# A change to a kernel

A Trainium2 kernel in Tile for eight cores. Each change is traced through the code before it is run; then its result is given, and at the end why.

## The inputs

From the reference program:

~~~python
kernel_name = 'mk_recurrent_d1_jaxref_r8_50cd53'
~~~

The reference program's inputs, by name, type and shape, before any split over the cores:

~~~text
L0_attn_hidden_states: bfloat16 [8, 512, 128]
L0_attn_Wq: bfloat16 [256, 128]
L0_attn_bq: bfloat16 [256]
L0_attn_Wk: bfloat16 [256, 128]
L0_attn_bk: bfloat16 [256]
L0_attn_Wv: bfloat16 [256, 128]
L0_attn_bv: bfloat16 [256]
L0_attn_Wo: bfloat16 [128, 256]
L0_attn_bo: bfloat16 [128]
L0_ffn_wq: bfloat16 [128, 128]
L0_ffn_wk: bfloat16 [128, 128]
L0_ffn_wv: bfloat16 [128, 128]
L0_ffn_wp: bfloat16 [128, 128]
L0_ffn_wo: bfloat16 [128, 128]
L0_ffn_ln1_g: bfloat16 [128]
L0_ffn_ln1_b: bfloat16 [128]
L0_ffn_ln2_g: bfloat16 [128]
L0_ffn_ln2_b: bfloat16 [128]
L0_ffn_sel_w: bfloat16 [128, 32]
L0_ffn_keys: bfloat16 [32, 128, 128]
L0_ffn_values: bfloat16 [32, 128, 128]
~~~

## The kernel

This version passes the check below. Lines that stand in the diff are not repeated here, as marked.

~~~python
import numpy as np
import concourse.bass as bass
import concourse.tile as tile
from concourse import mybir
F32 = mybir.dt.float32
F16 = mybir.dt.float16
BF16 = mybir.dt.bfloat16
ALU = mybir.AluOpType
AF = mybir.ActivationFunctionType
AX = mybir.AxisListType
S, D, H, E = 512, 128, 16, 32
NF = 59
NKEEP = 54
R_Q = 2 * NF
R_M = R_Q + 8
SHIFT = 70.0
R_OK = 1e33
def input_shard_spec():
    return {"L0_attn_hidden_states": (("core_a", "core_b", "hbm"), None, None)}
def _tables():
    f = 1.0 / 10000.0 ** (np.arange(0, D, 2, dtype=np.float64) / D)
    low = f[NKEEP:]
    n = NF - NKEEP
    lo2, hi2 = low[-1] ** 2, low[0] ** 2
    th = np.cos((2 * np.arange(n) + 1) * np.pi / (2 * n))
    nodes2 = (lo2 + hi2) / 2 + (hi2 - lo2) / 2 * th
    nodes = np.sqrt(nodes2)
    L = np.ones((n, len(low)))
    for a in range(n):
        for c in range(n):
            if c != a:
                L[a] *= (low**2 - nodes2[c]) / (nodes2[a] - nodes2[c])
    fr = np.concatenate([f[:NKEEP], nodes])
    csin = np.zeros((NF, 64))
    ccos = np.zeros((NF, 64))
    csin[:NKEEP, :NKEEP] = ccos[:NKEEP, :NKEEP] = np.eye(NKEEP)
    ccos[NKEEP:, NKEEP:] = L
    csin[NKEEP:, NKEEP:] = L * low[None, :] / nodes[:, None]
    mg = np.zeros((128, 2, 128))
    mg[:64, 0, :NF] = csin.T
    mg[64:, 0, NF:R_Q] = ccos.T
    mg[64:, 1, :NF] = ccos.T
    mg[:64, 1, NF:R_Q] = -csin.T
    ident_q = np.zeros((128, 2, 128))
    for g in range(4):
        for d in range(8):
            ident_q[32 * g + d, 0, R_Q + d] = 1.0
    tok = (4 * np.arange(128)[None, :] + np.arange(4)[:, None]).reshape(-1)
    ang = fr[:, None] * tok[None, :]
    phi = np.zeros((128, S))
    phi[:NF], phi[NF:R_Q] = np.sin(ang), np.cos(ang)
    phi[R_M] = 1.0
    rc = np.zeros((128, S))
    rs = np.zeros((128, S))
    rc[:NF] = rc[NF:R_Q] = np.cos(ang)
    rs[:NF] = rs[NF:R_Q] = np.sin(ang)
    rc[R_Q : R_Q + 8] = 1.0
    rot = np.concatenate([np.stack([rc[:, 256 * h : 256 * h + 256], rs[:, 256 * h : 256 * h + 256]], 1) for h in (0, 1)], 1)
    return mg, ident_q, phi, rot
def kernel(tc, ins, outs):
    nc = tc.nc
    out = outs[0]
    mg, ident_q, phi, rot_np = _tables()
    mgf = mg.reshape(128, 256)
    mg_hi = mgf.astype(np.float16)
    mg_lo = (mgf - mg_hi.astype(np.float64)).astype(np.float16)
    c_16 = nc.inline_tensor(
        np.concatenate([np.eye(128), mg_hi, mg_lo, ident_q.reshape(128, 256)], axis=1).astype(np.float16), name="c_16"
    )
    c_id32 = nc.inline_tensor(np.eye(128).astype(np.float32), name="c_id32")
    c_rot = nc.inline_tensor(rot_np.astype(np.float32).reshape(128, 1024), name="c_rot")
    c_phi = nc.inline_tensor(phi.astype(np.float16), name="c_phi")
    A = lambda n: ins["L0_attn_" + n]
    W = lambda n: ins["L0_ffn_" + n]
    v, s, g, t = nc.vector, nc.scalar, nc.gpsimd, nc.tensor
    sc8 = float(1.0 / np.sqrt(8.0))
    sc128 = float(1.0 / np.sqrt(128.0))
    with (
        tc.sbuf_pool(name="const", bufs=1) as cp,
        tc.sbuf_pool(name="work", bufs=3) as wk,
        tc.sbuf_pool(name="pbuf", bufs=4) as pb,
# ... lines 82 to 87 stand in the diff
        nc.sync.dma_start(out=x[:], in_=A("hidden_states").rearrange("o (p f) d -> p (o f) d", f=4))
        wraw = {n: cp.tile([128, 128], BF16, name="raw_" + n) for n in ("wq", "wk", "wp", "wv", "wo")}
        s.dma_start(out=wraw["wp"][:], in_=W("wp")[:, :])
        c16 = cp.tile([128, 896], F16, name="c16")
        s.dma_start(out=c16[:], in_=c_16[:, :])
        id16 = c16[:, 0:128]
        for n in ("wk", "wq"):
            s.dma_start(out=wraw[n][:], in_=W(n)[:, :])
        vecs = cp.tile([128, 4], BF16, name="vecs")
        ld = nc.sync.dma_start
        for k, n in enumerate(("ln1_g", "ln1_b")):
            ld(out=vecs[:, k : k + 1], in_=W(n).rearrange("(p o) -> p o", o=1))
        id32t = cp.tile([128, 128], F32, name="id32")
        id32 = id32t[:]
        ld(out=id32, in_=c_id32[:, :])
        kst = [cp.tile([128, 4, S], F16, name=f"kst{q}") for q in range(4)]
        aw = cp.tile([128, 3, 2, 128], BF16, name="aw")
        for k, n in enumerate(("Wq", "Wk")):
            ld(out=aw[:, k], in_=A(n).rearrange("(h p) d -> p h d", h=2))
        abq = cp.tile([128, 2, 2], BF16, name="abq")
        ld(out=abq[:, 0, :], in_=A("bq").rearrange("(h p) -> p h", h=2))
        ld(out=kst[0][:], in_=c_phi[:, :].unsqueeze(1).to_broadcast([128, 4, S]))
        rot = cp.tile([128, 2, 2, 256], F32, name="rot")
        rv = c_rot[:, :].rearrange("p (h a b) -> p h a b", h=2, a=2)
        ld(out=rot[:, 0], in_=rv[:, 0])
        ld(out=wraw["wv"][:], in_=W("wv")[:, :])
        ld(out=aw[:, 2], in_=A("Wv").rearrange("(h p) d -> p h d", h=2))
        awo = cp.tile([128, 2, 128], BF16, name="awo")
        ld(out=awo[:], in_=A("Wo").rearrange("d (h e) -> d h e", h=2))
# ... lines 117 to 135 stand in the diff
            v.bn_stats(st6[:, b, :], x[:, b, :])
        for b in range(4):
            v.bn_aggr(mv[:, b, :], st6[:, b, :])
        r12 = cp.tile([128, 2, 4], F32, name="r12")
        s.activation(r12[:, 1, :], mv[:, :, 1], AF.Ln, bias=epst[:, 1:2], scale=1.0 + 1e-5)
# ... lines 141 to 258 stand in the diff
            v.reciprocal(rc_[:], sm)
            v.tensor_mul(
                acc[:, 2 * hf : 2 * hf + 2, 4 * q : 4 * q + 4, :], pv[:, :, :, 0:8],
                rc_[:].unsqueeze(3).to_broadcast([128, 2, 4, 8]),
            )
        def unsafe(hf):
            mx = wk.tile([128, 1], F32, name="mx")
            v.tensor_reduce(mx[:], sums[:, hf].rearrange("p q k -> p (q k)"), axis=AX.X, op=ALU.max)
            ps = psa.tile([1, 128], F32, name="mx_ps", tag="a")
            mc_ = wk.tile([128, 1], F32, name="mc_")
            v.tensor_scalar(mc_[:], mx[:], R_OK, None, op0=ALU.is_ge)
            t.transpose(ps[:], mc_[:], id32)
            fl = cp.tile([1, 1], mybir.dt.int32, name=f"fl{hf}")
            v.tensor_reduce(fl[:], ps[:], axis=AX.X, op=ALU.max)
            return fl
        def exact_if(hf, fl):
            flag = nc.values_load(fl[0:1, 0:1], min_val=0, max_val=1, skip_runtime_bounds_check_because="is_ge gives 0 or 1")
            with tc.If(flag > 0):
                for q in range(4):
                    with tc.For_i(0, 4, 1) as j:
                        uh = wk.tile([128, 256], F16, name="uh")
                        kh = wk.tile([128, S], F16, name="kh")
                        vh = wk.tile([128, 4, 9], F16, name="vh")
                        v.tensor_copy(uh[0:R_M], U[q][0:R_M, hf, bass.ds(j, 1), :].rearrange("p o i -> p (o i)"))
                        v.tensor_copy(kh[:], kst[q][:, bass.ds(j, 1), :].rearrange("p o i -> p (o i)"))
                        v.tensor_copy(vh[:], vaug[:, :, bass.ds(4 * q + j, 1), :].rearrange("p b o d -> p b (o d)"))
                        negm = wk.tile([128, 2], F32, name="negx")
                        for b in range(2):
                            ps = psa.tile([128, S], F32, name="sx_ps", tag="a")
                            t.matmul(ps[:], uh[0:R_M, 128 * b : 128 * (b + 1)], kh[0:R_M, :], start=True, stop=True)
                            v.tensor_reduce(negm[:, b : b + 1], ps[:], axis=AX.X, op=ALU.max, negate=True)
                        ps = psa.tile([2, 128], F32, name="mx2_ps", tag="a")
                        t.transpose(ps[:], negm[:], id32)
                        mt = wk.tile([2, 128], F16, name="mtx")
                        v.tensor_copy(mt[:], ps[:])
                        nc.sync.dma_start(out=uh[R_M : R_M + 1, :].rearrange("o (b p) -> o b p", b=2), in_=mt[:])
                        ps = pst.tile([128, 4, 256], F32, name="stx_ps", tag="st")
                        for jb in range(4):
                            t.matmul(ps[:, jb, :], kh[0 : R_M + 1, 128 * jb : 128 * (jb + 1)], uh[0 : R_M + 1, :], start=True, stop=True)
                        pt = pb.tile([128, 4, 256], BF16, name="ptx", tag="pt")
                        s.activation(pt[:], ps[:], AF.Exp, scale=sc8)
                        pv = psm.tile([128, 2, 9], F32, name="pvx", tag="m")
                        for b in range(2):
                            for jb in range(4):
                                t.matmul(pv[:, b, :], pt[:, jb, 128 * b : 128 * (b + 1)], vh[:, jb, :], start=jb == 0, stop=jb == 3)
                        rc_ = wk.tile([128, 2, 1], F32, name="rcx")
                        v.reciprocal(rc_[:], pv[:, :, 8:9])
# ... lines 306 to 319 stand in the diff
            for h in range(2):
                t.matmul(ps[:, 128:129], aw[:, 1, h, :], abq[:, 0, h : h + 1], start=h == 0, stop=h == 1)
            mc = cp.tile([128, 128], F16, name="mc")
# ... lines 323 to 339 stand in the diff
            ncw = cp.tile([128, 128], F16, name="ncw")
            s.activation(ncw[:], ps[:], AF.Copy)
            ps = psm.tile([1, 128], F32, name="bo_ps", tag="m")
            for h in range(2):
                t.matmul(ps[:], abq[:, 1, h : h + 1], wot[:, h, :], start=h == 0, stop=False)
# ... lines 345 to 356 stand in the diff
            for c in range(2):
                ps = pst.tile([128, 2, S], F32, name="sc_ps", tag="st")
                for k in range(2):
                    b = 2 * c + k
                    t.matmul(ps[:, k, :], tt[:, 128 * b : 128 * (b + 1)], xnt[:], start=True, stop=True)
                nmc = wk.tile([128, 2], F32, name="nmc")
                v.tensor_reduce(nmc[:], ps[:], axis=AX.X, op=ALU.max, negate=True)
                v.tensor_scalar(nm[:, 2 * c : 2 * c + 2], nmc[:], sc128, None, op0=ALU.mult)
# ... lines 365 to 370 stand in the diff
                for k in range(2):
# ... lines 372 to 382 stand in the diff
        src = cp.tile([128, 4, 128], F32, name="src")
        gbc = [cp.tile([128, E, 256], F16, name=f"gbc{hf}") for hf in range(2)]
        x2 = [cp.tile([128, 256], F16, name=f"x2_{hf}") for hf in range(2)]
        gds = [nc.dram_tensor(f"gd{hf}", [E, 256], F16, kind="Internal") for hf in range(2)]
        def project(hf):
            bs = slice(2 * hf, 2 * hf + 2)
            ps = psa.tile([128, 256], F16, name="at_ps", tag="a")
            for b in range(2):
# ... lines 391 to 400 stand in the diff
                v.bn_stats(st2[:, b, :], src[:, 2 * hf + b, :])
            for b in range(2):
                v.bn_aggr(mv2[:, b, :], st2[:, b, :])
# ... lines 404 to 409 stand in the diff
            ps = psa.tile([128, 256], F32, name="z2_ps", tag="a")
# ... lines 411 to 421 stand in the diff
            top = wk.tile([128, 2, 8], F32, name="top")
            for b in range(2):
                v.max(top[:, b, :], lg[:, b, :])
            v.tensor_scalar(ex[:], ex[:], 1.0, None, op0=ALU.add)
            v.reciprocal(ex[:], ex[:])
# ... lines 427 to 432 stand in the diff
            gt = wk.tile([E, 256], F16, name="gt")
            v.tensor_copy(gt[:], gt_ps[:])
            gd = gds[hf]
            nc.sync.dma_start(out=gd[:, :], in_=gt[:])
            for q in range(4):
# ... lines 438 to 465 stand in the diff
            v.tensor_scalar(sg_[:], ff[:], -80.0, None, op0=ALU.max)
            s.activation(sg_[:], sg_[:], AF.Exp, scale=-1.0)
            v.tensor_mul(ff[:], ff[:], sout[:, bs])
            v.tensor_scalar(sg_[:], sg_[:], 1.0, None, op0=ALU.add)
# ... lines 470 to 519 stand in the diff
            for hf in range(2):
                inc = cc.remote_dma_broadcast_einops(every[hf][:], mine[hf][:], remote_sem=cc.sems[hf], repeat="R p f -> S p R f")
                cc.wait_inc(cc.sems[hf], inc, acquire=[every[hf][:]])
                nc.sync.dma_start(
                    out=ov[:, :, 2 * hf : 2 * hf + 2, :].rearrange("p r f d -> p r (f d)"), in_=every[hf][:]
                )
~~~

## The check

Each version is built for the chip and then run in the instruction-level simulator with its race detector on. The run must end, and the outputs must be finite and agree with the reference within bounds. A version can fail by a data race, a semaphore race, a deadlock, NaN or inf, wrong values, a read of memory that it has not written, or a refusal by the build. The simulator fills memory that was never written with NaN and refuses most reads of bytes that still belong to an earlier tile. Tile gives a tile its slot at its first write; tiles of one tag take their slots in the order in which the code first writes them, while other ready work may be reordered; a deadlock over slots is found when the kernel is built.

## Change 1, to the kernel above

~~~diff
--- before.py
+++ after.py
@@ -82,6 +82,7 @@
         tc.psum_pool(name="ps_a", bufs=2) as psa,
         tc.psum_pool(name="ps_st", bufs=2) as pst,
         tc.psum_pool(name="ps_m", bufs=2) as psm,
+        tc.manual_schedule(engines={mybir.EngineType.PE, mybir.EngineType.DVE, mybir.EngineType.Activation, mybir.EngineType.Pool}),
     ):
         s.preload_act_table_set("natural_log_exp_and_others")
         x = cp.tile([128, 4, 128], BF16, name="x")
@@ -117,19 +118,24 @@
         ld(out=abq[:, 1, :], in_=A("bv").rearrange("(h p) -> p h", h=2))
         abo = cp.tile([1, 128], BF16, name="abo")
         ld(out=abo[:], in_=A("bo").rearrange("(o d) -> o d", o=1))
-        wpsp = cp.tile([128, 4, 4, 32], BF16, name="wpsp")
-        v.memset(wpsp[:], 0.0)
-        v.tensor_copy(wpsp[:, :, :, 0:8], wraw["wp"][:].rearrange("p (t g d) -> p t g d", t=4, g=4))
-        wsp = cp.tile([128, 4, 4, 32], F16, name="wsp")
-        g.memset(wsp[:], 0.0)
-        g.tensor_copy(wsp[:, :, :, 0:8], wraw["wq"][:].rearrange("p (t g d) -> p t g d", t=4, g=4))
         epst = cp.tile([128, 2], F32, name="epst")
         v.memset(epst[:, 0:1], 1e-5)
         v.memset(epst[:, 1:2], 1e-10)
+        wpsp = cp.tile([128, 4, 4, 32], BF16, name="wpsp")
+        v.memset(wpsp[:], 0.0)
+        wsp = cp.tile([128, 4, 4, 32], F16, name="wsp")
+        g.memset(wsp[:], 0.0)
         ones = cp.tile([1, 128], BF16, name="ones")
         g.memset(ones[:], 1.0)
         vaug = cp.tile([128, 4, H, 9], F16, name="vaug")
         g.memset(vaug[:], 1.0)
+        w16 = cp.tile([128, 3, 128], F16, name="w16")
+        idb = cp.tile([128, 128], BF16, name="idb")
+        vecf = cp.tile([128, 4], F32, name="vecf")
+        g.tensor_copy(wpsp[:, :, :, 0:8], wraw["wp"][:].rearrange("p (t g d) -> p t g d", t=4, g=4))
+        g.tensor_copy(w16[:, 0, :], wraw["wk"][:])
+        g.tensor_copy(wsp[:, :, :, 0:8], wraw["wq"][:].rearrange("p (t g d) -> p t g d", t=4, g=4))
+        g.tensor_copy(idb[:], id16)
         st6 = wk.tile([128, 4, 6], F32, name="st6")
         mv = cp.tile([128, 4, 2], F32, name="mv")
         for b in range(4):
@@ -141,118 +147,128 @@
         s.activation(r12[:, 0, :], mv[:, :, 1], AF.Ln, bias=epst[:, 0:1])
         s.activation(r12[:], r12[:], AF.Exp, scale=-0.5)
         wg = cp.tile([128, 4, 2, 128], F16, name="wg")
-        for q in range(4):
-            ps = psm.tile([128, 256], F32, name="wg_ps", tag="m")
+        wgp = []
+        def wg_mm(q):
+            ps = (psa if q < 2 else psm).tile([128, 256], F32, name="wg_ps", tag="a" if q < 2 else "m")
             w = wpsp[:, q].rearrange("p g d -> p (g d)")
             t.matmul(ps[:], w, c16[:, 128:384], start=True, stop=False)
             t.matmul(ps[:], w, c16[:, 384:640], start=False, stop=True)
-            v.tensor_add(wg[:, q].rearrange("p a c -> p (a c)"), ps[:], c16[:, 640:896])
+            wgp.append(ps)
+        def wg_add(q):
+            v.tensor_add(wg[:, q].rearrange("p a c -> p (a c)"), wgp[q][:], c16[:, 640:896])
+        wg_mm(0)
+        wg_mm(1)
         z = cp.tile([128, 4, 128], F32, name="z")
-        xn = cp.tile([128, 4, 128], F32, name="xn")
         xn16 = cp.tile([128, 4, 128], F16, name="xn16")
+        nmr = cp.tile([128, 4], F32, name="nmr")
+        zt_ps = psm.tile([128, S], F32, name="zt_ps", tag="m")
         for b in range(4):
             v.tensor_scalar(z[:, b, :], x[:, b, :], mv[:, b, 0:1], r12[:, 1, b : b + 1], op0=ALU.subtract, op1=ALU.mult)
-        vecf = cp.tile([128, 4], F32, name="vecf")
+            t.transpose(zt_ps[:, 128 * b : 128 * (b + 1)], z[:, b, :], id32)
         v.tensor_copy(vecf[:, 0:2], vecs[:, 0:2])
-        zt_ps = psa.tile([128, S], F32, name="zt_ps", tag="a")
-        for b in range(4):
-            t.transpose(zt_ps[:, 128 * b : 128 * (b + 1)], z[:, b, :], id32)
+        v.scalar_tensor_tensor(nmr[:], mv[:, :, 0], -1.0, r12[:, 0, :], op0=ALU.mult, op1=ALU.mult)
         x1h = cp.tile([128, S], F16, name="x1h")
         x1f = cp.tile([128, S], F32, name="x1f")
         x1l = cp.tile([128, S], F16, name="x1l")
+        wg_add(0)
         s.activation(x1h[:], zt_ps[:], AF.Identity, scale=vecf[:, 0:1], bias=vecf[:, 1:2])
         v.tensor_scalar(x1f[:], zt_ps[:], vecf[:, 0:1], vecf[:, 1:2], op0=ALU.mult, op1=ALU.add)
         v.tensor_sub(x1l[:], x1f[:], x1h[:])
-        nmr = cp.tile([128, 4], F32, name="nmr")
-        v.scalar_tensor_tensor(nmr[:], mv[:, :, 0], -1.0, r12[:, 0, :], op0=ALU.mult, op1=ALU.mult)
+        wg_add(1)
         for b in range(4):
             s.activation(xn16[:, b, :], x[:, b, :], AF.Identity, scale=r12[:, 0, b : b + 1], bias=nmr[:, b : b + 1])
-        w16 = cp.tile([128, 3, 128], F16, name="w16")
-        g.tensor_copy(w16[:, 0, :], wraw["wk"][:])
-        g.tensor_copy(w16[:, 1, :], wraw["wv"][:])
-        kt_ps = psm.tile([128, S], F32, name="kt_ps", tag="m")
-        t.matmul(kt_ps[:], w16[:, 0, :], x1h[:], start=True, stop=False)
-        t.matmul(kt_ps[:], w16[:, 0, :], x1l[:], start=False, stop=True)
         kt = cp.tile([128, S], F16, name="kt")
-        s.activation(kt[:], kt_ps[:], AF.Copy)
+        qt = [cp.tile([128, S], F16, name=f"qt{q}") for q in range(4)]
+        selw = cp.tile([128, E], BF16, name="selw")
+        sel16 = cp.tile([128, E], F16, name="sel16")
         def k_rows(q):
             for j in range(4):
                 h = 4 * q + j
                 ld(out=kst[q][R_Q : R_Q + 8, j, :], in_=kt[8 * h : 8 * h + 8, :])
-        def load_rest():
-            for q in range(1, 4):
-                ld(out=kst[q][:], in_=c_phi[:, :].unsqueeze(1).to_broadcast([128, 4, S]))
-                k_rows(q)
-            ld(out=rot[:, 1], in_=rv[:, 1])
-            for k, n in enumerate(("ln2_g", "ln2_b")):
-                ld(out=vecs[:, 2 + k : 3 + k], in_=W(n).rearrange("(p o) -> p o", o=1))
-            ld(out=selw[:], in_=W("sel_w")[:, :])
-            ld(out=wraw["wo"][:], in_=W("wo")[:, :])
-            v.tensor_copy(vecf[:, 2:4], vecs[:, 2:4])
-            g.tensor_copy(w16[:, 2, :], wraw["wo"][:])
-            g.tensor_copy(sel16[:], selw[:])
-        selw = cp.tile([128, E], BF16, name="selw")
-        sel16 = cp.tile([128, E], F16, name="sel16")
-        k_rows(0)
-        qt = [cp.tile([128, S], F16, name=f"qt{q}") for q in range(4)]
-        for q in range(4):
+        def q_proj(q, eng):
             ps = psm.tile([128, S], F32, name="q_ps", tag="m")
             w = wsp[:, q].rearrange("p g d -> p (g d)")
             t.matmul(ps[:], w, x1h[:], start=True, stop=False)
             t.matmul(ps[:], w, x1l[:], start=False, stop=True)
-            s.activation(qt[q][:], ps[:], AF.Copy)
-        v_ps = psm.tile([128, 4, 128], F32, name="v_ps", tag="m")
-        for b in range(4):
-            t.matmul(v_ps[:, b, :], x1h[:, 128 * b : 128 * (b + 1)], w16[:, 1, :], start=True, stop=True)
-        s.activation(vaug[:, :, :, 0:8], v_ps[:].rearrange("p b (h d) -> p b h d", d=8), AF.Copy)
+            if eng is s:
+                s.activation(qt[q][:], ps[:], AF.Copy)
+            else:
+                v.tensor_copy(qt[q][:], ps[:])
+        kt_ps = psa.tile([128, S], F32, name="kt_ps", tag="a")
+        t.matmul(kt_ps[:], w16[:, 0, :], x1h[:], start=True, stop=False)
+        t.matmul(kt_ps[:], w16[:, 0, :], x1l[:], start=False, stop=True)
+        q_proj(0, v)
+        s.activation(kt[:], kt_ps[:], AF.Copy)
+        k_rows(0)
+        for q in range(1, 4):
+            ld(out=kst[q][:], in_=c_phi[:, :].unsqueeze(1).to_broadcast([128, 4, S]))
+            k_rows(q)
+        ld(out=rot[:, 1], in_=rv[:, 1])
+        for k, n in enumerate(("ln2_g", "ln2_b")):
+            ld(out=vecs[:, 2 + k : 3 + k], in_=W(n).rearrange("(p o) -> p o", o=1))
+        ld(out=selw[:], in_=W("sel_w")[:, :])
+        ld(out=wraw["wo"][:], in_=W("wo")[:, :])
         acc = cp.tile([128, 4, H, 8], F16, name="acc")
         sums = cp.tile([128, 2, 4, 8], F32, name="sums")
         U = [cp.tile([128, 2, 4, 256], F16, name=f"U{q}") for q in range(4)]
-        def build_u(hf, q):
+        xn = cp.tile([128, 4, 128], F32, name="xn")
+        unit = lambda n: (n // 16, n % 16 // 4, n % 4)
+        ST, PT, NEGM, PV = {}, {}, {}, {}
+        def build_u(n):
+            hf, q, j = unit(n)
             cols = slice(256 * hf, 256 * hf + 256)
-            for j in range(4):
-                rows = slice(32 * j, 32 * j + 8)
-                gp = psa.tile([128, 2, 256], F32, name="g_ps", tag="a")
-                t.matmul(gp[:, 0, :], wg[rows, q, 0, :], qt[q][rows, cols], start=True, stop=True)
-                t.matmul(gp[:, 1, :], wg[rows, q, 1, :], qt[q][rows, cols], start=True, stop=True)
-                cs = wk.tile([128, 2, 256], F32, name="cs")
-                v.tensor_mul(cs[:], gp[:], rot[:, hf])
-                g.tensor_add(U[q][:, hf, j, :], cs[:, 0, :], cs[:, 1, :])
-        def sample_max(hf, q):
-            negm = wk.tile([128, 2, 2, 2], F32, name="negm")
-            for jj in range(2):
-                ps = psa.tile([128, 4, 128], F32, name="ss_ps", tag="a")
-                for k in range(4):
-                    j, b = 2 * jj + k // 2, k % 2
-                    t.matmul(
-                        ps[:, k, :], U[q][0:R_M, hf, j, 128 * b : 128 * (b + 1)], kst[q][0:R_M, j, 0:128],
-                        start=True, stop=True,
-                    )
-                v.tensor_reduce(negm[:, jj].rearrange("p a b -> p (a b)"), ps[:], axis=AX.X, op=ALU.max, negate=True)
+            rows = slice(32 * j, 32 * j + 8)
+            gp = psa.tile([128, 2, 256], F32, name="g_ps", tag="a")
+            t.matmul(gp[:, 0, :], wg[rows, q, 0, :], qt[q][rows, cols], start=True, stop=True)
+            t.matmul(gp[:, 1, :], wg[rows, q, 1, :], qt[q][rows, cols], start=True, stop=True)
+            cs = wk.tile([128, 2, 256], F32, name="cs")
+            v.tensor_mul(cs[:], gp[:], rot[:, hf])
+            g.tensor_add(U[q][:, hf, j, :], cs[:, 0, :], cs[:, 1, :])
+        def sample(n):
+            hf, q, j1 = unit(n)
+            jj = j1 // 2
+            if jj == 0:
+                NEGM[n // 4] = wk.tile([128, 2, 2, 2], F32, name="negm")
+            negm = NEGM[n // 4]
+            ps = psa.tile([128, 4, 128], F32, name="ss_ps", tag="a")
+            for k in range(4):
+                j, b = 2 * jj + k // 2, k % 2
+                t.matmul(
+                    ps[:, k, :], U[q][0:R_M, hf, j, 128 * b : 128 * (b + 1)], kst[q][0:R_M, j, 0:128],
+                    start=True, stop=True,
+                )
+            v.tensor_reduce(negm[:, jj].rearrange("p a b -> p (a b)"), ps[:], axis=AX.X, op=ALU.max, negate=True)
+        def max_row(n):
+            hf, q, _ = unit(n)
             ps = psa.tile([8, 128], F32, name="mt_ps", tag="a")
-            t.transpose(ps[:], negm[:].rearrange("p c a b -> p (c a b)"), id32)
+            t.transpose(ps[:], NEGM[n // 4][:].rearrange("p c a b -> p (c a b)"), id32)
             mt = wk.tile([8, 128], F16, name="mt")
             v.tensor_scalar(mt[:], ps[:], -SHIFT / sc8, None, op0=ALU.add)
-            nc.sync.dma_start(
-                out=U[q][R_M : R_M + 1, hf].rearrange("o h (b p) -> o (h b) p", b=2), in_=mt[:]
-            )
-        def attend(hf, q):
-            pv = psm.tile([128, 2, 4, 9], F32, name="pv", tag="m")
-            for j in range(4):
-                ps = pst.tile([128, 4, 256], F32, name="st_ps", tag="st")
+            ld(out=U[q][R_M : R_M + 1, hf].rearrange("o h (b p) -> o (h b) p", b=2), in_=mt[:])
+        def scores(n):
+            hf, q, j = unit(n)
+            ps = pst.tile([128, 4, 256], F32, name="st_ps", tag="st")
+            for jb in range(4):
+                t.matmul(
+                    ps[:, jb, :], kst[q][0 : R_M + 1, j, 128 * jb : 128 * (jb + 1)], U[q][0 : R_M + 1, hf, j, :],
+                    start=True, stop=True,
+                )
+            PT[n] = pb.tile([128, 4, 256], BF16, name="pt")
+            s.activation(PT[n][:], ps[:], AF.Exp, scale=sc8)
+        def values(n):
+            hf, q, j = unit(n)
+            if j == 0:
+                PV[n // 4] = psm.tile([128, 2, 4, 9], F32, name="pv", tag="m")
+            pv = PV[n // 4]
+            for b in range(2):
                 for jb in range(4):
                     t.matmul(
-                        ps[:, jb, :], kst[q][0 : R_M + 1, j, 128 * jb : 128 * (jb + 1)], U[q][0 : R_M + 1, hf, j, :],
-                        start=True, stop=True,
+                        pv[:, b, j, :], PT[n][:, jb, 128 * b : 128 * (b + 1)], vaug[:, jb, 4 * q + j, :],
+                        start=jb == 0, stop=jb == 3,
                     )
-                pt = pb.tile([128, 4, 256], BF16, name="pt")
-                s.activation(pt[:], ps[:], AF.Exp, scale=sc8)
-                for b in range(2):
-                    for jb in range(4):
-                        t.matmul(
-                            pv[:, b, j, :], pt[:, jb, 128 * b : 128 * (b + 1)], vaug[:, jb, 4 * q + j, :],
-                            start=jb == 0, stop=jb == 3,
-                        )
+        def normalize(n):
+            hf, q, _ = unit(n)
+            pv = PV[n // 4]
             sm = sums[:, hf, q, :].rearrange("p (b h) -> p b h", b=2)
             v.tensor_copy(sm, pv[:, :, :, 8])
             rc_ = wk.tile([128, 2, 4], F32, name="rc")
@@ -306,14 +322,16 @@
                         ah = wk.tile([128, 2, 8], F16, name="ah")
                         v.tensor_mul(ah[:], pv[:, :, 0:8], rc_[:].to_broadcast([128, 2, 8]))
                         v.tensor_copy(acc[:, 2 * hf : 2 * hf + 2, bass.ds(4 * q + j, 1), :].rearrange("p b o d -> p b (o d)"), ah[:])
-                project(hf)
+                for _ in project(hf):
+                    pass
         sout = cp.tile([128, 4, 128], F32, name="sout")
         def complex_attention():
-            xt_ps = psa.tile([128, S], F16, name="xt_ps", tag="a")
+            xt_ps = psm.tile([128, S], F16, name="xt_ps", tag="m")
             for b in range(4):
                 t.transpose(xt_ps[:, 128 * b : 128 * (b + 1)], xn16[:, b, :], id16)
             xnt = cp.tile([128, S], F16, name="xnt")
             s.activation(xnt[:], xt_ps[:], AF.Copy)
+            yield
             ps = psm.tile([128, 132], F32, name="mc_ps", tag="m")
             for h in range(2):
                 t.matmul(ps[:, 0:128], aw[:, 0, h, :], aw[:, 1, h, :], start=h == 0, stop=h == 1)
@@ -323,17 +341,18 @@
             s.activation(mc[:], ps[:, 0:128], AF.Copy)
             cb = cp.tile([128, 1], F32, name="cb")
             s.activation(cb[:], ps[:, 128:129], AF.Copy)
+            yield
             ps = psm.tile([128, S], F32, name="tt_ps", tag="m")
             t.matmul(ps[:], mc[:], xnt[:], start=True, stop=True)
             tt = cp.tile([128, S], F16, name="tt")
             s.activation(tt[:], ps[:], AF.Identity, bias=cb[:, 0:1])
-            idb = cp.tile([128, 128], BF16, name="idb")
-            g.tensor_copy(idb[:], id16)
+            yield
             ps = psm.tile([128, 2, 128], BF16, name="wot_ps", tag="m")
             for h in range(2):
                 t.transpose(ps[:, h, :], awo[:, h, :], idb[:])
             wot = cp.tile([128, 2, 128], BF16, name="wot")
             s.activation(wot[:], ps[:], AF.Copy)
+            yield
             ps = psm.tile([128, 128], F32, name="nc_ps", tag="m")
             for h in range(2):
                 t.matmul(ps[:], aw[:, 2, h, :], wot[:, h, :], start=h == 0, stop=h == 1)
@@ -345,12 +364,14 @@
             t.matmul(ps[:], ones[0:1, 0:1], abo[:], start=False, stop=True)
             bor = cp.tile([1, 128], F16, name="bor")
             s.activation(bor[:], ps[:], AF.Copy)
+            yield
             ps = psm.tile([128, 4, 128], F32, name="vo_ps", tag="m")
             for b in range(4):
                 t.matmul(ps[:, b, :], xnt[:, 128 * b : 128 * (b + 1)], ncw[:], start=True, stop=False)
                 t.matmul(ps[:, b, :], ones[:], bor[:], start=False, stop=True)
             vo = cp.tile([128, 4, 128], F16, name="vo")
             s.activation(vo[:], ps[:], AF.Copy)
+            yield
             nm = cp.tile([128, 4], F32, name="nm")
             csum = cp.tile([128, 4], F32, name="csum")
             pc = cp.tile([128, 4, S], BF16, name="pc")
@@ -365,6 +386,7 @@
                 for k in range(2):
                     b = 2 * c + k
                     s.activation(pc[:, b, :], ps[:, k, :], AF.Exp, scale=sc128, bias=nm[:, b : b + 1], accum_out=csum[:, b : b + 1])
+                yield
             pct = cp.tile([128, 4, S], BF16, name="pct")
             for jj in range(2):
                 ps = psm.tile([128, 2, S], BF16, name="pct_ps", tag="m")
@@ -372,11 +394,13 @@
                     for b in range(4):
                         jb = 2 * jj + k
                         t.transpose(ps[:, k, 128 * b : 128 * (b + 1)], pc[:, b, 128 * jb : 128 * (jb + 1)], idb[:])
-                v.tensor_copy(pct[:, 2 * jj : 2 * jj + 2, :], ps[:])
+                (s.copy if jj else v.tensor_copy)(pct[:, 2 * jj : 2 * jj + 2, :], ps[:])
+                yield
             ps = psm.tile([128, 4, 128], F32, name="so_ps", tag="m")
             for b in range(4):
                 for jb in range(4):
                     t.matmul(ps[:, b, :], pct[:, jb, 128 * b : 128 * (b + 1)], vo[:, jb, :], start=jb == 0, stop=jb == 3)
+            yield
             rs_ = cp.tile([128, 4], F32, name="rs_")
             v.reciprocal(rs_[:], csum[:])
             v.tensor_mul(sout[:], ps[:], rs_[:].unsqueeze(2).to_broadcast([128, 4, 128]))
@@ -391,10 +415,12 @@
                 t.transpose(ps[:, 128 * b : 128 * (b + 1)], acc[:, 2 * hf + b].rearrange("p h d -> p (h d)"), id16)
             at = wk.tile([128, 256], F16, name="at")
             v.tensor_copy(at[:], ps[:])
+            yield
             ps = psa.tile([128, 2, 128], F32, name="wo_ps", tag="a")
             for b in range(2):
                 t.matmul(ps[:, b, :], at[:, 128 * b : 128 * (b + 1)], w16[:, 2, :], start=True, stop=True)
             v.tensor_add(src[:, bs], ps[:], xn[:, bs])
+            yield
             st2 = wk.tile([128, 2, 6], F32, name="st2")
             mv2 = wk.tile([128, 2, 2], F32, name="mv2")
             for b in range(2):
@@ -404,6 +430,7 @@
             r3 = wk.tile([128, 2], F32, name="r3")
             s.activation(r3[:], mv2[:, :, 1], AF.Ln, bias=epst[:, 0:1])
             s.activation(r3[:], r3[:], AF.Exp, scale=-0.5)
+            yield
             z2 = wk.tile([128, 2, 128], F32, name="z2")
             for b in range(2):
                 v.tensor_scalar(z2[:, b, :], src[:, 2 * hf + b, :], mv2[:, b, 0:1], r3[:, b : b + 1], op0=ALU.subtract, op1=ALU.mult)
@@ -411,11 +438,13 @@
             for b in range(2):
                 t.transpose(ps[:, 128 * b : 128 * (b + 1)], z2[:, b, :], id32)
             v.tensor_scalar(x2[hf][:], ps[:], vecf[:, 2:3], vecf[:, 3:4], op0=ALU.mult, op1=ALU.add)
+            yield
             lg_ps = psa.tile([128, 2, E], F32, name="lg_ps", tag="a")
             for b in range(2):
                 t.matmul(lg_ps[:, b, :], x2[hf][:, 128 * b : 128 * (b + 1)], sel16[:], start=True, stop=True)
             lg = wk.tile([128, 2, E], F32, name="lg")
             v.tensor_copy(lg[:], lg_ps[:])
+            yield
             ex = wk.tile([128, 2, E], F32, name="ex")
             v.tensor_scalar(ex[:], lg[:], -80.0, None, op0=ALU.max)
             s.activation(ex[:], ex[:], AF.Exp, scale=-1.0)
@@ -427,6 +456,7 @@
             gate = wk.tile([128, 2, E], F16, name="gate")
             for b in range(2):
                 v.scalar_tensor_tensor(gate[:, b, :], lg[:, b, :], top[:, b, 3:4], ex[:, b, :], op0=ALU.is_ge, op1=ALU.mult)
+            yield
             gt_ps = psa.tile([E, 256], F16, name="gt_ps", tag="a")
             for b in range(2):
                 t.transpose(gt_ps[:, 128 * b : 128 * (b + 1)], gate[:, b, :], id16)
@@ -438,28 +468,43 @@
                 sl = slice(8 * q, 8 * q + 8)
                 nc.sync.dma_start(out=gbc[hf][:, sl, :], in_=gd[sl, :].unsqueeze(0).to_broadcast([128, 8, 256]))
         mine = [cp.tile([128, 256], BF16, name=f"mine{hf}") for hf in range(2)]
-        def experts(hf, kinds):
-            bs = slice(2 * hf, 2 * hf + 2)
+        keys = cp.tile([128, E, 128], BF16, name="keys")
+        vals = cp.tile([128, E, 128], BF16, name="vals")
+        def load_experts():
+            for q in range(8):
+                sl = slice(4 * q, 4 * q + 4)
+                ld(out=keys[:, sl, :], in_=W("keys")[sl].rearrange("e d h -> d e h"))
+                ld(out=vals[:, sl, :], in_=W("values")[sl].rearrange("e h d -> h e d"))
+        def experts(hf, kinds, pool, tag):
+            per = E // len(kinds)
             y_ps = psm.tile([128, 2, 128], F32, name="y_ps", tag="m")
-            for e4 in range(E // 4):
-                ps = pst.tile([128, 4, 256], F32, name="h_ps", tag="st")
-                hg = pb.tile([128, 4, 256], F16, name="hg")
-                gb = gbc[hf][:, 4 * e4 : 4 * e4 + 4, :]
-                for k in range(4):
-                    t.matmul(ps[:, k, :], keys[:, 4 * e4 + k, :], x2[hf][:], start=True, stop=True)
-                if kinds[e4] == "D":
-                    v.scalar_tensor_tensor(hg[:], ps[:], 0.0, gb, op0=ALU.max, op1=ALU.mult)
-                else:
-                    hr = pb.tile([128, 4, 256], F16, name="hr")
-                    s.activation(hr[:], ps[:], AF.Relu)
-                    (v if kinds[e4] == "A" else g).tensor_mul(hg[:], hr[:], gb)
-                for k in range(4):
-                    e = 4 * e4 + k
+            late = None
+            def second(i, hg):
+                for k in range(per):
+                    e = per * i + k
                     for b in range(2):
                         t.matmul(
                             y_ps[:, b, :], hg[:, k, 128 * b : 128 * (b + 1)], vals[:, e, :],
                             start=(e == 0 and b == 0), stop=(e == E - 1), skip_group_check=True,
                         )
+            for i, kind in enumerate(kinds):
+                ps = pool.tile([128, per, 256], F32, name="h_ps", tag=tag)
+                hg = pb.tile([128, per, 256], F16, name="hg")
+                gb = gbc[hf][:, per * i : per * i + per, :]
+                for k in range(per):
+                    t.matmul(ps[:, k, :], keys[:, per * i + k, :], x2[hf][:], start=True, stop=True)
+                if kind == "D":
+                    v.scalar_tensor_tensor(hg[:], ps[:], 0.0, gb, op0=ALU.max, op1=ALU.mult)
+                else:
+                    hr = pb.tile([128, per, 256], F16, name="hr")
+                    s.activation(hr[:], ps[:], AF.Relu)
+                    (v if kind == "A" else g).tensor_mul(hg[:], hr[:], gb)
+                if late:
+                    second(*late)
+                late = (i, hg)
+                yield
+            second(*late)
+            bs = slice(2 * hf, 2 * hf + 2)
             ff = wk.tile([128, 2, 128], F32, name="ff")
             v.tensor_add(ff[:], y_ps[:], src[:, bs])
             sg_ = wk.tile([128, 2, 128], F32, name="sg_")
@@ -470,50 +515,78 @@
             v.reciprocal(sg_[:], sg_[:])
             v.tensor_mul(ff[:], ff[:], sg_[:])
             v.tensor_add(mine[hf][:].rearrange("p (f d) -> p f d", f=2), ff[:], x[:, bs])
-        def load_experts():
-            for q in range(4):
-                sl = slice(8 * q, 8 * q + 8)
-                ld(out=keys[:, sl, :], in_=W("keys")[sl].rearrange("e d h -> d e h"))
-                ld(out=vals[:, sl, :], in_=W("values")[sl].rearrange("e h d -> h e d"))
-        keys = cp.tile([128, E, 128], BF16, name="keys")
-        vals = cp.tile([128, E, 128], BF16, name="vals")
-        build_u(0, 0)
-        sample_max(0, 0)
-        load_rest()
-        build_u(0, 1)
-        sample_max(0, 1)
-        attend(0, 0)
-        complex_attention()
-        build_u(0, 2)
-        sample_max(0, 2)
-        attend(0, 1)
-        for b in range(4):
-            g.tensor_scalar(xn[:, b, :], x[:, b, :], mv[:, b, 0:1], r12[:, 0, b : b + 1], op0=ALU.subtract, op1=ALU.mult)
-        load_experts()
-        build_u(0, 3)
-        sample_max(0, 3)
-        attend(0, 2)
-        build_u(1, 0)
-        sample_max(1, 0)
-        attend(0, 3)
-        fl0 = unsafe(0)
-        build_u(1, 1)
-        sample_max(1, 1)
-        attend(1, 0)
-        project(0)
-        build_u(1, 2)
-        sample_max(1, 2)
-        attend(1, 1)
-        exact_if(0, fl0)
-        build_u(1, 3)
-        sample_max(1, 3)
-        attend(1, 2)
-        attend(1, 3)
-        fl1 = unsafe(1)
-        project(1)
-        experts(0, "DDDADADA")
-        exact_if(1, fl1)
-        experts(1, "DAPDADAP")
+            yield
+        done = object()
+        step = lambda it: next(it, done)
+        def drain(it):
+            while step(it) is not done:
+                pass
+        cx = complex_attention()
+        LEAD = 11
+        pj0, pj1 = project(0), project(1)
+        ex0 = None
+        fl = [None, None]
+        for n in range(-LEAD, 34):
+            if n == -8:
+                wg_mm(2)
+                wg_add(2)
+                q_proj(1, s)
+            if n == -7:
+                wg_mm(3)
+                wg_add(3)
+                g.tensor_copy(w16[:, 1, :], wraw["wv"][:])
+            if n == -5:
+                q_proj(2, s)
+            if n == -4:
+                v_ps = psm.tile([128, 4, 128], F32, name="v_ps", tag="m")
+                for b in range(4):
+                    t.matmul(v_ps[:, b, :], x1h[:, 128 * b : 128 * (b + 1)], w16[:, 1, :], start=True, stop=True)
+                s.activation(vaug[:, :, :, 0:8], v_ps[:].rearrange("p b (h d) -> p b h d", d=8), AF.Copy)
+            if n == -2:
+                q_proj(3, s)
+            if 0 <= n < 32:
+                scores(n)
+            if n + LEAD < 32:
+                build_u(n + LEAD)
+            m = n + LEAD - 3
+            if 0 <= m < 32 and m % 2 == 1:
+                sample(m)
+            m = n + LEAD - 4
+            if 0 <= m < 32 and m % 4 == 3:
+                max_row(m)
+            if n < 4:
+                step(cx)
+                if n in (-10, -9):
+                    step(cx)
+            if n == 1:
+                drain(cx)
+                for b in range(4):
+                    g.tensor_scalar(xn[:, b, :], x[:, b, :], mv[:, b, 0:1], r12[:, 0, b : b + 1], op0=ALU.subtract, op1=ALU.mult)
+                v.tensor_copy(vecf[:, 2:4], vecs[:, 2:4])
+                g.tensor_copy(w16[:, 2, :], wraw["wo"][:])
+                g.tensor_copy(sel16[:], selw[:])
+                load_experts()
+            if 1 <= n < 33:
+                values(n - 1)
+                if n % 4 == 0:
+                    normalize(n - 1)
+            if n == 17:
+                fl[0] = unsafe(0)
+            if 18 <= n < 25:
+                step(pj0)
+            if n == 25:
+                drain(pj0)
+                exact_if(0, fl[0])
+                ex0 = experts(0, "DDDADADADADADADA", psa, "a")
+            if n >= 29:
+                step(ex0)
+        fl[1] = unsafe(1)
+        while step(pj1) is not done:
+            step(ex0)
+            step(ex0)
+        drain(ex0)
+        exact_if(1, fl[1])
+        drain(experts(1, "DAPDADAP", pst, "st"))
         every = [cp.tile([128, 8, 256], BF16, name=f"every{hf}") for hf in range(2)]
         ov = out.rearrange("r (p f) d -> p r f d", p=128)
         with tc.collective(replica_groups=[list(range(8))], shared_outs=[every[0][:], every[1][:]], sems=2) as cc:
~~~

### Trace

**Step 1. Hunks in order.**
- 82: adds `tc.manual_schedule` for PE, DVE, Activation and Pool; the SP engine is not listed.
- 117: moves the memsets; `wpsp`, `w16[:,0]`, `wsp` and `idb` are now filled on Pool.
- 141: wg tiles 0 and 1 move to tag "a" and `zt_ps` to "m"; `kt_ps` moves to "a"; q projections are deferred; `build_u`, `sample`, `max_row`, `scores`, `values`, `normalize` become per-unit functions with dicts `PT`, `NEGM`, `PV`.
- 306 to 372: `exact_if` drains `project`; `complex_attention` becomes a generator with `xt_ps` on "m"; one `pct` copy moves to ACT.
- 391 to 427: yields in `project`.
- 438: `experts` takes pool and tag, with `per = E // len(kinds)` and a one-step-late second matmul.
- 470: the driver loop `for n in range(-LEAD, 34)`.

**Step 2. PSUM space.** "a" has two slots of one bank: its largest tile is `[128, S]` F32 or `[128, 2, 256]` F32, 2048 bytes. "st" has two slots of 4096 bytes, 4 banks. "m" has two slots of one bank. The sum is 2 + 4 + 2 = 8. The new `h_ps` on "a" is `[128, 2, 256]` F32, 2048 bytes, because the 16-letter string gives per = 2. The 8-letter string on "st" gives per = 4, 4096 bytes. `xt_ps` is F16, 1024 bytes. Both fit the eight banks of 2 KiB that the Trainium skill's PSUM page gives.

**Step 3. Prologue with fixed order.** Could PE wait on a slot whose reader stands behind something that needs PE? "a" takes wg0, wg1, then `kt_ps`, which needs `wg_add(0)`. On DVE `wg_add(0)` precedes `x1f`, and depends only on `wg_mm(0)`, issued earlier. "m" takes `zt_ps` and then `q_ps` 0 in the second slot. PE's kt matmuls need `x1h` (ACT), `x1l` (DVE) and `w16[:,0]` (Pool); those need the transposes, already earlier on PE. `build_u(0)` takes wg1's slot, freed by `wg_add(1)`, which precedes it on DVE. No cycle.

**Step 4. New producers before reads.** `wpsp` gets `v.memset`, then `g.tensor_copy` from `raw_wp`, both traced before `wg_mm(0)`. `vecf` is created before `v.tensor_copy(vecf[:, 0:2], ...)`, which comes before `x1h`. `nmr` is written before the `xn16` loop. All new Pool operands are SBUF, so the ban on PSUM for that engine does not bite.

**Step 5. Are wg and qt written before `build_u` reads them?** `build_u(n + 11)`: q = 0 at n = -11..-8 uses wg0 and qt0 from the prologue. q = 1 starts at n = -7; `wg_add(1)` is done and `q_proj(1)` ran at -8. q = 2 starts at -3; `wg_add(2)` at -8, `q_proj(2)` at -5. q = 3 starts at 1; `wg_add(3)` at -7, `q_proj(3)` at -2. hf = 1 starts at n = 5 with everything present, and `rot[:, 1]` is loaded by the printed `ld`.

**Step 6. Sampling and the max row.** At n = -7, m = 1: `sample(1)` reads j = 0, 1, built at -11 and -10. At -5, `sample(3)` reads j = 2, 3, built at -9 and -8. `max_row(3)` runs at -4, after both halves of `NEGM[0]` are written. `scores(0)` comes at 0, after the DMA of row R_M was traced. Last: `max_row(31)` at 24, before `scores(28)` at 28. The Pool add writes all 128 rows of a unit first and the DMA overwrites row 126 later; both touch one tile, so the dependence is tracked. The layout "c a b" equals j-major, b-minor, which the out view `(h b)` expects.

**Step 7. The "m" tag through the complex path.** There are 11 yields, so 12 segments: -11 xt; -10 mc, tt; -9 wot, then nc and bo; -8 vo; -7 and -6 the `sc_ps` pair on "st"; -5 and -4 pct; -3 so; -2 the reader of so. Only `so_ps` is left unread at a yield. At -2 `q_proj(3)` needs one slot while `so_ps` holds the other: the remaining slot's last holder, pct or `v_ps`, was copied out at -4. `q_ps` 3 is copied out at once. Closed by `v.tensor_mul(sout[:], ps[:], ...)` in the same trip. `v_ps` at -4 reads `w16[:, 1]`, filled at -7.

**Step 8. PV tiles.** `PV[0]` is first written at n = 1 and normalized at 4; `PV[1]` at 5 and 8; `PV[7]` at 29 and 32. Each normalize follows the fourth `values`: at n = 4, `values(3)` and then `normalize(3)`. One slot at a time. `PT[n]` is read one trip later, so at most two of four pb slots are live.

**Step 9. Does `exact_if(0)` at n = 25 starve?** By then `scores(25)` and `values(24)` have run, so `PV[6]` and `PT[25]` are live across the If. `pvx` needs one "m" slot and has the other; `ptx` has three of four. Both "st" slots have been read by their Exp. "a" is idle: `build_u` ended at 20, `sample` at 23, `max_row` at 24, `project(0)` is drained. Nothing inside waits for a reader placed after the If. Its matmuls with start=True clear another bank than `PV[6]`, whose groups are also each already closed.

**Step 10. Project timing.** `unsafe(0)` at 17 reads sums completed by `normalize(15)` at 16. `project(0)` has 7 segments over 18..24. It reads `xn`, `w16[:, 2]`, `vecf[:, 2:4]` and `sel16`, all written at n = 1. Each "a" tile is read within its own segment, so interleaving with `g_ps` holds no slot over a yield. `unsafe(1)` follows `normalize(31)` at 32.

**Step 11. Experts.** `ex0` steps at 29..33 (5), then twice for each of pj1's 6 successful steps (12): 17 segments, exactly 16 chunks plus the tail. `y_ps` is first written at 30, while `PV[7]` holds the other "m" slot. Could start clear partial sums? Only e = 0, b = 0 starts; b = 1 finds clear bits and overwrites, and later matmuls add, the idiom the Trainium skill's PSUM page permits for disjoint columns. `second(*late)` after the loop covers e = 30, 31, so stop occurs. hg is held one step with four slots. `drain(pj0)` and `exact_if(0)` precede the first step of `ex0`, so x2 and src of half 0 are final.

**Step 12. Weighing.** No slot cycle, stale read or early read was found. The riskiest new access is `pvx` beside the live `PV[6]`; the second "m" slot closes it. How the builder treats `manual_schedule` around If and the collective is not visible. The forecast is a pass.

Verdict before the run: it passes the check (chance of passing: 82 in 100).

### Result

The version deadlocked.

~~~text
concourse.bass_interp.DeadlockException: Deadlock detected!
Tile ptx_1280 (needed by I-1244, BassTileConditionalBlock from kernel.py::292) is waiting for a slot of tag 'pt' of pool 'pbuf' (bufs=4); only 1 of that tag's slots is held (by pt_1226), but this control-flow block can't start until as many are free as its body uses.
If the tiles on a line above must be live at the same time, raise bufs= for their tag or give some of them another tag.
Core 0, ins I-1501, InstMatmult from kernel.py::252 deadlocked waiting for instruction I-1378, InstMatmult from kernel.py::313 to start in instruction I-1501
Core 0, ins I-1501, InstMatmult from kernel.py::252 deadlocked waiting for instruction I-1244, BassTileConditionalBlock from kernel.py::292 to start in instruction I-1501
Core 0, ins I-1501, InstMatmult from kernel.py::252 deadlocked waiting for instruction I-1327, InstMatmult from kernel.py::313 to start in instruction I-1501
Core 0, ins I-1502, InstMatmult from kernel.py::252 deadlocked waiting for instruction I-1501, InstMatmult from /op
~~~

## Trying a fix

The conditional block I-1244 cannot start: its body needs more `pt` slots than are free, while `pt_1226` holds one of four. `exact_if` traces one `ptx` for each of its four `q` loops, so four slots is the likely need. In trip 25 `scores(25)` writes `PT[25]`, `exact_if(0, fl[0])` follows under `if n == 25:`, and `values(25)` comes only in trip 26. The fixed PE order puts that reader behind the block. `PV[6]`, first written by `values(24)` and normalized in trip 28, likewise denies the four `pvx` tiles both "m" slots. A repair can place the block where neither tag is live. In trip 24 `normalize(23)` has freed `PV[5]` and `project(0)` finishes; only `scores(24)` must move behind the block. `exact_if(1, fl[1])` already follows the last `values` and `normalize`.

~~~diff
--- before.py
+++ after.py
@@ -545,5 +545,5 @@
             if n == -2:
                 q_proj(3, s)
-            if 0 <= n < 32:
+            if 0 <= n < 32 and n != 24:
                 scores(n)
             if n + LEAD < 32:
@@ -575,7 +575,8 @@
             if 18 <= n < 25:
                 step(pj0)
-            if n == 25:
+            if n == 24:
                 drain(pj0)
                 exact_if(0, fl[0])
+                scores(n)
                 ex0 = experts(0, "DDDADADADADADADA", psa, "a")
             if n >= 29:
~~~

At the new place all `PT` up to 23 are read, `PV[5]` is normalized, and `max_row(31)` and the seventh step of `pj0` have left "a" empty, so all slots of "pt", "m", "st" and "a" can be free. `scores(24)` still precedes `values(24)` in trip 25, and `ex0` still starts at 29 with its 17 segments. Space is unchanged. The remaining risk is a second fault later in the order that the build had not reached. Chance of passing: 84 in 100.

The patched version passed the check.

The pass confirms that the block can start once it stands in trip 24, before `scores(24)`. The need of four `pt` slots already follows from the message: one of the four was held, and the three free ones were too few. The pass does not test the "m" conflict separately, and the patched version was not run on a chip. The patch cures the fault for the check. It gives up some overlap: unit 24's scores and Exp no longer precede `values(23)`, and they, `values(24)` and unit 25's scores now stand behind the block. No other printed place needs mending.

## Why change 1 failed

The rule comes from the message: a control-flow block starts only when as many slots of a tag are free as the tiles first written in its whole body take, so a slot that these tiles need must not be held by a tile whose last reader stands behind the block in a fixed order. Before the change, `exact_if(0, fl0)` followed `attend(1, 1)`, which had traced every reader of the `pt` and `pv` tiles written up to then.

On a chip. The build stops while the instructions are being ordered, so no program exists and nothing reaches a chip.

The trace in hindsight. Step 9 reached the right place and closed it wrongly: "`ptx` has three of four" and "`pvx` needs one "m" slot and has the other". It assumed that the body takes one slot at a time, as straight-line code would. It did not count the tiles that the unrolled `for q in range(4)` makes, nor ask what must be free before the block starts as a unit.

Its sentence "Nothing inside waits for a reader placed after the If" misses that the whole block waits. The step had just listed `PT[25]` and `PV[6]` as live across the If, and the driver loop places their last readers in later trips. The printed loops and the pool sizes gave the count; the fixed PE order gave the cycle.

Step 12 repeated the error by offering the second "m" slot as the closing line. The patched version uses a point that Steps 8 and 10 already supply: in trip 24 `normalize(23)` has run and `project(0)` ends. Only `scores(24)` had to wait. The 12 segments of the complex path in Step 7 and the 17 steps of `ex0` in Step 11 hold on recount.

To carry over. When a software pipeline is wrapped around a conditional block, count the tiles that the block's whole unrolled body takes from each tag, and check that no slot it needs is held by a tile whose last reader is traced after the block on an engine in manual order.
